# A change to a kernel

A Trainium2 kernel in Tile. Each change is traced through the code before it is run; then its result is given, and at the end why.

## The inputs

From the reference program:

~~~python
kernel_name = 'mk_conv_preact_d2_conv_nchw96_fb47f2'
~~~

The reference program's inputs, by name, type and shape:

~~~text
x: float32 [8, 96, 128, 128]
L0_conv_W_is: float32 [384, 96, 1, 3]
L0_conv_b_is: float32 [384]
L0_conv_W_ss: float32 [384, 96, 3]
L0_conv_b_ss: float32 [384]
L1_conv_dec_filters: float32 [384, 1, 6, 6]
L1_conv_rec_w: float32 [96, 4, 6, 6]
L1_conv_ln_w: float32 [96]
L1_conv_ln_b: float32 [96]
L1_conv_se_w1: float32 [18, 288]
L1_conv_se_b1: float32 [18]
L1_conv_se_w2: float32 [288, 18]
L1_conv_se_b2: float32 [288]
L1_conv_in_proj_w: float32 [384, 96]
L1_conv_conv_w: float32 [192, 1, 3, 3]
L1_conv_conv_b: float32 [192]
L1_conv_x_proj_w: float32 [4, 38, 192]
L1_conv_dt_w: float32 [4, 192, 6]
L1_conv_dt_b: float32 [4, 192]
L1_conv_A_logs: float32 [768, 16]
L1_conv_Ds: float32 [768]
L1_conv_out_norm_w: float32 [192]
L1_conv_out_norm_b: float32 [192]
L1_conv_out_proj_w: float32 [96, 192]
~~~

## The kernel

This version passes the check below. Parts that the changes do not touch are left out, as marked.

~~~python
from contextlib import ExitStack
import concourse.bass as bass
import concourse.tile as tile
from concourse import mybir
from concourse._compat import with_exitstack
F32 = mybir.dt.float32
AF = mybir.ActivationFunctionType
ALU = mybir.AluOpType
AX = mybir.AxisListType
PSUM = bass.MemoryType.PSUM
DRAM = bass.MemoryType.DRAM
B, C, H, W = 8, 96, 128, 128
H2, W2 = H // 2, W // 2
L = H2 * W2
DI = 192
NS = 16
NG = 3
# ... lines 18 to 28 stand in the diff
    mv = small.tile([C, B, 2], F32, name=f"mv_{tag}")
    for b in range(B):
# ... lines 31 to 44 left out
    nc.scalar.activation(std, gv_ps, AF.Sqrt, bias=eps[:C])
# ... lines 46 to 48 left out
def forward_kernel(ctx: ExitStack, tc: tile.TileContext, i, out):
# ... lines 50 to 57 left out
    u_d = per_image("u_d", [2, DI, L])
    sz_d = per_image("sz_d", [DI, L])
    bc_d = per_image("bc_d", [4, 2 * NS, L])
    dt_d = per_image("dt_d", [128, L])
    yf_d = per_image("yf_d", [128, 3, L])
    y_d = per_image("y_d", [2, DI, L])
# ... lines 64 to 69 left out
    with ExitStack() as s:
        wp = s.enter_context(tc.tile_pool(name="l0w", bufs=1))
        blk = s.enter_context(tc.tile_pool(name="l0blk", bufs=2))
# ... lines 73 to 81 left out
        def place(lanes, chunk, src):
            for m in range(3):
                nc.sync.dma_start(wq[lanes, chunk, m, 0:96], src[:, m, :])
                nc.sync.dma_start(wq[lanes, chunk, m, 96:128], src[:, 3, 32 * m:32 * m + 32])
# ... lines 86 to 105 left out
            xb = blk.tile([128, B, RB * W], F32, name="xb")
# ... lines 107 to 111 left out
        with tc.tile_pool(name="gn0ps", bufs=2, space=PSUM) as ps:
# ... lines 113 to 125 left out
        ps = s.enter_context(tc.tile_pool(name="l0ps", bufs=2, space=PSUM))
        for k in range(NBLK):
            rows = slice(k * RB, (k + 1) * RB)
            xb = blk.tile([128, B, RB * W], F32, name="xb")
# ... lines 130 to 183 left out
        with tc.tile_pool(name="gn1ps", bufs=2, space=PSUM) as pn:
# ... lines 185 to 193 left out
    with ExitStack() as s:
        wp = s.enter_context(tc.tile_pool(name="bw", bufs=1))
# ... lines 196 to 206 left out
        with tc.tile_pool(name="setup", bufs=1) as su, tc.tile_pool(name="setps", bufs=1, space=PSUM) as sps:
# ... lines 208 to 214 left out
            wl = su.tile([128, 2, NG, 3, 3, 4], F32, name="wl")
# ... lines 216 to 241 left out
            wl = su.tile([128, 2, NG, 3, 3, 4], F32, name="wl2")
# ... lines 243 to 263 left out
            w0 = su.tile([C, 2 * DI], F32, name="w0")
# ... lines 265 to 276 left out
            nc.sync.dma_start(cwb, i["conv_w"].unsqueeze(0).to_broadcast([C + 1, 9, DI]))
            nc.vector.tensor_tensor(wc[:, :, 0:DI], cwb, w1n[:, 0:DI].unsqueeze(1).to_broadcast([C + 1, 9, DI]), ALU.mult)
            cb = su.tile([C + 1, DI], F32, name="cb")
            nc.sync.dma_start(cb[C:C + 1, :], i["conv_b"].rearrange("d o -> o d"))
# ... lines 281 to 290 stand in the diff
        xw = wp.tile([128, 2, 2, 128], F32, name="xw")
        nc.vector.memset(xw, 0.0)
        for odr in range(2):
            bc0, dt0 = (0, 64) if odr == 0 else (64, 0)
            for kk in range(2):
                k = odr + 2 * kk
                for part_i, (d0, m) in enumerate(((0, 128), (128, 64))):
# ... lines 298 to 304 left out
        ident = wp.tile([128, 128], F32, name="ident")
        nc.sync.dma_start(ident, i["ident"])
        dtrow = [64, 0, 96, 32]
        dw = wp.tile([128, 2, 3, 128], F32, name="dw")
# ... lines 309 to 313 left out
        av = wp.tile([128, 2, 3, NS], F32, name="av")
        for k in range(4):
            r, p, h0 = dtrow[k], k // 2, k % 2
            nc.sync.dma_start(onecol[r + 6:r + 7, h0:h0 + 1], one)
            for q in range(3):
                ds = slice(64 * ((q + h0) % 3), 64 * ((q + h0) % 3) + 64)
                hs = slice(64 * h0, 64 * h0 + 64)
# ... lines 321 to 326 stand in the diff
        on = wp.tile([128, 128], F32, name="on")
        nc.vector.memset(on, 1.0 / DI)
        ceny = wp.tile([128, 2, DI], F32, name="ceny")
        nc.vector.memset(ceny, 0.0)
        for part_i, (d0, m) in enumerate(parts):
            nc.sync.dma_start(ceny[0:m, part_i, d0:d0 + m], i["ident"][0:m, 0:m])
        nc.vector.tensor_scalar_add(ceny, ceny, -1.0 / DI)
        dsk = wp.tile([128, 2, 4], F32, name="dsk")
        dsum = wp.tile([128, 2], F32, name="dsum")
        onw = wp.tile([128, 2, 2], F32, name="onw")
        wo = wp.tile([128, 2, C], F32, name="wo")
        wow = wp.tile([128, 2, 2, C], F32, name="wow")
        for part_i, (d0, m) in enumerate(parts):
# ... lines 340 to 362 left out
        nc.vector.tensor_scalar_mul(b2n, b2n, -1.0)
        xps = [wp.tile([C + 1, 18, W2 + 2], F32, name=f"xp{t}") for t in range(2)]
# ... lines 365 to 373 stand in the diff
        pinned = {}
        seen = [len(tc.nc.cur_bb.bb.instructions)]
        def pin():
            traced = tc.nc.cur_bb.bb.instructions
            for ins in traced[seen[0]:]:
                prev = pinned.get(ins.engine)
                if prev is not None:
                    tc.add_manual_dep(ins, prev.name, mybir.DependencyInfo(
                        mybir.DependencyClass.NoSync, mybir.DependencyReason.DATA), reason="order of the slots")
# ... lines 383 to 389 stand in the diff
            def advance(self, now):
                self.at = now
                self.next = next(self.gen, None)
                if self.next is None:
# ... lines 394 to 402 stand in the diff
            moved = True
# ... lines 404 to 410 stand in the diff
                            continue
                        for r in job.take:
                            free[r] -= 1
                        job.started = True
                        job.advance(now[0] - 99)
                        job.at = now[0] - 99
                    while not job.done:
                        eng, us, wait, take, give = job.next
                        if eng not in engines or now[0] < job.at + wait or not takes(take):
# ... lines 420 to 423 left out
                        for r in take:
                            free[r] -= 1
                        held = give
                        job.advance(now[0])
                        for r in held:
                            free[r] += 1
# ... lines 430 to 437 stand in the diff
        EARLY, LATE = ("SP", "PE", "ACT"), ("DVE", "POOL")
        BANK, SHORT, NONE = ("bank",), ("short",), ()
        def hasten(job):
            if not job.done:
                job.due, job.rank = min(job.due, now[0]), -1e9
                for a in job.after:
                    hasten(a)
        def drain(until):
            for job in until:
                hasten(job)
            jobs.sort(key=lambda j: j.rank)
            while not all(j.done for j in until):
                big = dict(SP=1e9, PE=1e9, ACT=1e9, DVE=1e9, POOL=1e9)
                write(dict(big), EARLY, big)
                write(dict(big), LATE, big)
                now[0] += 1
                pin()
        def analysis(b, begin, end):
            part = io.tile([96, GW, H2 // 16], F32, name="part")
            llss, us, made, was = {}, {}, {}, {}
            NJ = H2 // 16
            def due(j, o=0.0):
                return begin + (end - begin) * (j + o) / (NJ + 1)
            def bands(j, g):
                yield "SP", 0, 0, NONE, NONE
                if g % 3 == 0:
                    llss[j, g // 3] = short("lls")
# ... lines 465 to 471 stand in the diff
                for px in range(2):
                    yield "ACT", 1.15, (3 if px == 0 else 0), (("ph",) if px == 0 else NONE), (("raw",) if px else NONE)
                    if px == 0:
                        ph = io.tile([128, 9, W2 + 2], F32, name="ph")
                    p = slice(64 * px, 64 * px + 64)
                    nc.scalar.activation(ph[p, :, 1:W2 + 1], raw[p, :, px::2], AF.Identity,
                                         scale=scr[p, g, b:b + 1], bias=bir[p, g, b:b + 1])
# ... lines 479 to 493 left out
            def norm(j, oy):
                yield "PE", 1.72, 1, BANK, NONE
                pm = ps.tile([C, 512], F32, name="pm", tag="mm")
                for hf in range(2):
                    nc.tensor.matmul(pm, cen[:, hf, oy, :], llss[j, hf][0:C], start=(hf == 0), stop=(hf == 1))
                yield "ACT", 0.6, 1, NONE, NONE
                sq = short("sq")
                nc.scalar.activation(sq[0:C], pm, AF.Square)
                yield "DVE", 0.68, 0, NONE, BANK
                xc = short("xc")
                nc.vector.tensor_copy(xc[0:C], pm)
                yield "PE", 0.86, 1, BANK, NONE
                pv = ps.tile([C, 512], F32, name="pv", tag="mm")
                nc.tensor.matmul(pv, om, sq[0:C], start=True, stop=True)
                yield "ACT", 1.25, 1, NONE, NONE
                nc.scalar.activation(pv, pv, AF.Ln, bias=eps[:C])
                nc.scalar.activation(pv, pv, AF.Exp, scale=-0.5)
                yield "DVE", 0.8, 0, NONE, BANK
                xp, other = xps[j % 2], xps[(j + 1) % 2]
                x3, v3 = (t.rearrange("p (r w) -> p r w", w=W2) for t in (xc[0:C], pv))
                nc.vector.tensor_mul(xp[0:C, 1 + oy:17 + oy:2, 1:W2 + 1], x3, v3)
                r, k, inside = (0, 0, j > 0) if oy == 0 else (17, 7, j < NJ - 1)
                nc.gpsimd.memset(xp[C:C + 1, r, 1:W2 + 1], 1.0 if inside else 0.0)
                if inside:
                    nc.vector.tensor_mul(other[0:C, 17 - r, 1:W2 + 1], x3[:, k], v3[:, k])
                else:
                    nc.gpsimd.memset(xp[0:C, r, :], 0.0)
# ... lines 521 to 529 left out
            def project(j, part_i):
                d0, m = parts[part_i]
                xp, r = xps[j // 2 % 2], j % 2 * 8
                pc = None
                for t0 in range(0, 9, 3):
                    yield "PE", 2.6, (1 if t0 == 0 else 0), (BANK if t0 == 0 else NONE), NONE
                    if t0 == 0:
                        pc = ps.tile([128, 8, W2], F32, name="pc", tag="mm")
                    for tap in range(t0, t0 + 3):
                        ty, tx = divmod(tap, 3)
                        nc.tensor.matmul(pc, wc[:, tap, d0:d0 + 128], xp[:, r + ty:r + ty + 8, tx:tx + W2],
                                         start=(tap == 0), stop=(tap == 8))
# ... lines 542 to 548 stand in the diff
                if part_i == 1:
                    yield "SP", 0, 0, NONE, NONE
                    nc.sync.dma_start(sz_d[b][128:192, 512 * j:512 * j + 512], u[64:128])
            def gate(j):
                yield "PE", 0.86, 1, BANK, NONE
                pz = ps.tile([128, 8, W2], F32, name="pz", tag="mm")
# ... lines 555 to 559 left out
            def x_proj(odr, rhs, at):
                bp, dp = (slice(0, 64), slice(64, 128)) if odr == 0 else (slice(64, 128), slice(0, 64))
                yield "PE", 1.72, 1, BANK, NONE
                px = ps.tile([128, 512], F32, name="px", tag="mm")
                for part_i, (d0, m) in enumerate(parts):
                    nc.tensor.matmul(px, xw[0:m, odr, part_i, :], rhs[part_i], start=(part_i == 0), stop=(part_i == 1))
                yield "ACT", 0.68, 1, NONE, BANK
                bcs = short("bcs")
                nc.scalar.activation(bcs, px, AF.Identity, bias=onecol[:, odr:odr + 1])
                yield "ACT", 1.0, 0, NONE, NONE
# ... lines 570 to 590 stand in the diff
                nc.vector.tensor_reduce(pooled, part, AX.X, ALU.add)
                yield "PE", 0.9, 1, BANK, NONE
                p1 = ps.tile([18, 1], F32, name="p1", tag="mm")
                for g in range(GW):
                    nc.tensor.matmul(p1, w1[:, g, :], pooled[:, g:g + 1], start=(g == 0), stop=(g == GW - 1))
                yield "ACT", 0.25, 1, NONE, BANK
                hs = io.tile([18, 1], F32, name="hs")
                nc.scalar.activation(hs, p1, AF.Relu, bias=b1)
                for g in range(GW):
# ... lines 600 to 603 left out
                    at = attn[:, g, b:b + 1]
                    nc.scalar.activation(at, p2, AF.Exp, scale=-1.0, bias=b2n[:, g:g + 1])
                    nc.scalar.activation(at, at, AF.Ln, bias=1.0)
                    nc.scalar.activation(at, at, AF.Exp, scale=-1.0)
            def put(at, gen, **more):
                return add(at, gen, urgent=60, **more)
            ends, last_bands = [], []
            normed, rows, old = {}, {}, []
# ... lines 612 to 618 stand in the diff
                gt = put(at(0.2), gate(j), after=normed[j // 2], take=SHORT * 2, give=SHORT * 2)
# ... lines 620 to 630 stand in the diff
                bd = []
                for g in range(GW):
                    bd.append(put(due(j, 0.16 * g), bands(j, g), after=[bd[g - g % 3]] if g % 3 else [],
                                  take=SHORT * (1 if g % 3 else 2) + ("raw", "wa"), give=SHORT))
                last_bands.extend(bd)
# ... lines 636 to 642 stand in the diff
                conv(2 * j)
            conv(2 * NJ - 1)
            return ends, put(due(NJ), attention(), after=last_bands)
        def synthesis(b, begin, end, after):
# ... lines 647 to 654 left out
            def block(g, j):
                cs = slice(16 * g, 16 * g + 16)
                yield "SP", 0, 0, NONE, NONE
                ph = (io.tile([128, 9, W2 + 2], F32, name="ph").rearrange("p r w -> p (r w)")
# ... lines 659 to 662 left out
                if j == H2 // 16 - 1:
                    nc.gpsimd.memset(ph[:, 8, :], 0.0)
                for oy in range(2):
                    m0, m1 = max(8 * j - 1 + oy, 0), min(8 * j + 8 + oy, H2 // 2)
                    t = m0 - (8 * j - 1 + oy)
                    p = 64 * oy
# ... lines 669 to 675 stand in the diff
                pd = None
                for k, ty in enumerate((0, 1)):
                    yield "PE", 2.6, (3 if k == 0 else 0), (BANK if k == 0 else NONE), NONE
                    if k == 0:
                        pd = ps.tile([128, 8, W2], F32, name="pd", tag="mm")
# ... lines 681 to 693 left out
            done, wt = [], {}
            for g in range(GW):
                at = lambda j: begin + (end - begin) * (nb * g + j) / (nb * GW)
                wt[g] = add(at(-2), weights(g), after=[*after, *(done[-2 * nb:-nb] if g > 1 else [])])
                for j in range(nb):
                    done.append(add(at(j), block(g, j), after=[*after, wt[g]], take=("raw", "ph"), give=("raw",)))
            return done
# ... lines 701 to 752 stand in the diff
                yield "SP", 0, 1, NONE, NONE
                nc.sync.dma_start(ll_d[b][:, o], lo[0:C])
# ... lines 755 to 799 stand in the diff
                                      bc_d[b][2 * p + h0, 2 * n0:2 * n0 + 2 * GN, c * CH:c * CH + CH].unsqueeze(0)
# ... lines 801 to 839 stand in the diff
        def y_out(b, c, q, y):
            yield "PE", 0.7, 1, BANK, NONE
            pt = ps.tile([128, CH], F32, name="pt", tag="mm")
            for t in range(CH // 128):
                nc.tensor.matmul(pt[:, 128 * t:128 * t + 128], y[:, 128 * t:128 * t + 128], ident,
                                 is_transpose=True, skip_group_check=True, start=(t == 0),
                                 stop=(t == CH // 128 - 1))
            yield "ACT", 0.92, 1, NONE, NONE
            nc.scalar.copy(y[0:64], pt[0:64])
# ... lines 849 to 965 stand in the diff
    import numpy as np
    a = {k: np.asarray(v) for k, v in inp.items()}
# ... lines 968 to 1018 left out
~~~

## The check

Each version is built for the chip and then run in the instruction-level simulator with its race detector on. The run must end, and the outputs must be finite and agree with the reference within bounds. A version can fail by a data race, a semaphore race, a deadlock, NaN or inf, wrong values, a read of memory that it has not written, or a refusal by the build. The simulator fills memory that was never written with NaN and refuses most reads of bytes that still belong to an earlier tile. Tile gives a tile its slot at its first write; tiles of one tag take their slots in the order in which the code first writes them, while other ready work may be reordered; a deadlock over slots is found when the kernel is built. The race detector takes semaphore waits and drains, with what follows from them, as order. Queue order serves between TensorE's matmuls and transposes, except in the row-tile case below; on another engine it does not order a compute instruction's write after an earlier compute instruction's read, whatever the distance. It also counts as data races, when nothing orders them, two engines on one PSUM bank and 32-partition quadrant, reads included; two matmuls from different row tiles of one tiling mode into one bank and quadrant; and two Pool instructions in which different Q7 cores both read or both write the same 16 partitions, the cores being counted from each operand's start partition. A wait on an engine's compute instruction covers its earlier compute instructions. Most reads of SBUF or PSUM bytes last written under another tensor's name are refused, padding included.

## Change 1, to the kernel above

~~~diff
--- before.py
+++ after.py
@@ -18,11 +18,11 @@
 RB = 4
 NBLK = H // RB
 GW = 6
-HALF = 32
+TURN = 16
 CH = 512
 NCHK = L // CH
 GN = 2
-NSHORT = 12
+NSHORT = 10
 GN_EPS = 1e-5
 LN_EPS = 1e-5
 def group_norm_affine(nc, small, psum, gmat, eps, stats, scale, bias, tag):
@@ -281,10 +281,10 @@
             nc.vector.tensor_add(wc[C:C + 1, 4, 0:DI], wc[C:C + 1, 4, 0:DI], cb[C:C + 1, :])
         sg = s.enter_context(tc.tile_pool(name="bsg", bufs=NSHORT))
         io = s.enter_context(tc.tile_pool(name="bio", bufs=2))
-        bcp = s.enter_context(tc.tile_pool(name="bbc", bufs=3))
+        bcp = s.enter_context(tc.tile_pool(name="bbc", bufs=6))
         sp = s.enter_context(tc.tile_pool(name="bs", bufs=2))
-        psh = s.enter_context(tc.tile_pool(name="bpsh", bufs=3, space=PSUM))
-        psy = s.enter_context(tc.tile_pool(name="bpsy", bufs=1, space=PSUM))
+        psh = s.enter_context(tc.tile_pool(name="bpsh", bufs=2, space=PSUM))
+        psy = s.enter_context(tc.tile_pool(name="bpsy", bufs=2, space=PSUM))
         ps = s.enter_context(tc.tile_pool(name="bps", bufs=2, space=PSUM))
         def short(name):
             return sg.tile([128, 512], F32, name=name, tag="short")
@@ -321,6 +321,7 @@
                 nc.sync.dma_start(dw[r:r + 6, p, q, hs], i["dt_wT"][k, :, ds])
                 nc.sync.dma_start(dw[r + 6:r + 7, p, q, hs], i["dt_b"][k, ds, :].rearrange("d o -> o d"))
                 nc.sync.dma_start(av[hs, p, q, :], i["A_logs"][k, ds, :])
+        nc.vector.tensor_scalar_max(av, av, -60.0)
         nc.scalar.activation(av, av, AF.Exp)
         nc.vector.tensor_scalar_mul(av, av, -1.0)
         parts = ((0, 128), (128, 64))
@@ -365,9 +366,9 @@
         for t in xps:
             nc.vector.memset(t, 0.0)
             nc.vector.memset(t[C:C + 1, :, 1:W2 + 1], 1.0)
-        turn_u = wp.tile([128, W2, HALF], F32, name="turn_u")
-        turn_y = wp.tile([128, H2, HALF], F32, name="turn_y")
-        turn_r = wp.tile([128, H2, HALF], F32, name="turn_r")
+        turn_u = wp.tile([128, W2, TURN], F32, name="turn_u")
+        turn_y = wp.tile([128, H2, TURN], F32, name="turn_y")
+        turn_r = wp.tile([128, H2, TURN], F32, name="turn_r")
         tc.no_sync_barrier()
         nc.scalar.preload_act_table_set("natural_log_exp_and_others")
         tc.no_sync_barrier()
@@ -383,7 +384,8 @@
                 pinned[ins.engine] = ins
             seen[0] = len(traced)
         class Job:
-            def __init__(self, due, gen, after=(), take=(), give=(), urgent=0):
+            def __init__(self, due, gen, after=(), take=(), give=(), urgent=0, slot=-1):
+                self.slot = slot
                 self.due, self.rank, self.gen, self.after = due, due - urgent, gen, list(after)
                 self.take, self.give = take, give
                 self.started, self.done, self.at = False, False, 0
@@ -394,9 +396,9 @@
                     self.done = True
                     for r in self.give:
                         free[r] += 1
-        free = dict(bank=2, short=NSHORT, raw=3, ph=2, wa=2)
+        free = dict(bank=2, short=NSHORT, raw=2, ph=2, wa=2, yf=2, dl=5)
         jobs = []
-        now = [0]
+        now, at_slot = [0], [-1]
         def takes(names):
             return all(free[r] >= names.count(r) for r in names)
         def write(left, engines, full):
@@ -404,7 +406,7 @@
             while moved:
                 moved = False
                 for job in list(jobs):
-                    if job.due > now[0] or not all(a.done and a.at < now[0] for a in job.after):
+                    if job.due > now[0] or job.slot > at_slot[0] or not all(a.done and a.at < now[0] for a in job.after):
                         continue
                     if not job.started:
                         if not takes(job.take):
@@ -430,8 +432,8 @@
                         moved = True
                     if job.done:
                         jobs.remove(job)
-        def add(due, gen, after=(), take=(), give=(), urgent=0):
-            job = Job(due, gen, after, take, give, urgent)
+        def add(due, gen, after=(), take=(), give=(), urgent=0, slot=-1):
+            job = Job(due, gen, after, take, give, urgent, slot)
             jobs.append(job)
             jobs.sort(key=lambda j: j.rank)
             return job
@@ -465,7 +467,7 @@
                 lls = llss[j, g // 3]
                 wa = io.tile([128, 6, 128], F32, name="wa")
                 nc.sync.dma_start(wa.rearrange("p t c -> p (t c)"), wa_d[:, 6 * 128 * g:6 * 128 * g + 6 * 128])
-                raw = io.tile([128, 9, W], F32, name="raw", bufs=3)
+                raw = io.tile([128, 9, W], F32, name="raw")
                 for px in range(2):
                     nc.sync.dma_start(raw[64 * px:64 * px + 64],
                                       x1_d[b, g, :, :, 8 * j:8 * j + 9, :].rearrange("q c t w -> (q c) t w"))
@@ -542,7 +544,7 @@
                 yield from silu(pc.rearrange("p r w -> p (r w)"), f"u{j}{part_i}")
                 u = made[f"u{j}{part_i}"]
                 yield "ACT", 1.45, 1, NONE, NONE
-                hl = 8 * j % HALF
+                hl = 8 * j % TURN
                 turn = (turn_u if part_i == 0 else turn_r)[0:m, :, hl:hl + 8]
                 nc.scalar.copy(turn.rearrange("p w h -> p h w"), u[0:m].rearrange("p (h w) -> p h w", w=W2))
                 nc.scalar.dma_start(u_d[b][0, d0:d0 + m, 512 * j:512 * j + 512], u[0:m])
@@ -570,21 +572,22 @@
                 for dst, src in ((bc_d[b][odr], bcs[bp.start:bp.start + 32]),
                                  (bc_d[b][odr + 2], bcs[bp.start + 32:bp.start + 64]),
                                  (dt_d[b][dp], bcs[dp])):
-                    nc.scalar.dma_start(at(dst), src if odr == 0 else src.rearrange("p (w h) -> p w h", h=HALF))
+                    nc.scalar.dma_start(at(dst), src if odr == 0 else src.rearrange("p (w h) -> p w h", h=TURN))
             def rows_done(j):
                 yield from x_proj(0, [made.pop(f"u{j}0"), made.pop(f"u{j}1")[0:64]],
                                   lambda d: d[:, 512 * j:512 * j + 512])
-            def columns(half, c):
-                nw = 512 // HALF
+            def columns(part, c):
+                nw = 512 // TURN
                 yield from x_proj(
                     1, [turn_u[:, nw * c:nw * c + nw, :].rearrange("p w h -> p (w h)"),
                         turn_r[0:64, nw * c:nw * c + nw, :].rearrange("p w h -> p (w h)")],
-                    lambda d: d.rearrange("r (w h) -> r w h", h=H2)[:, nw * c:nw * c + nw, HALF * half:HALF * half + HALF])
-            def turned(half):
+                    lambda d: d.rearrange("r (w h) -> r w h", h=H2)[:, nw * c:nw * c + nw, TURN * part:TURN * part + TURN])
+            def turned(part):
                 yield "ACT", 0.68, 1, NONE, NONE
-                dst = u_d[b][1].rearrange("d (w h) -> d w h", h=H2)[:, :, HALF * half:HALF * half + HALF]
+                dst = u_d[b][1].rearrange("d (w h) -> d w h", h=H2)[:, :, TURN * part:TURN * part + TURN]
                 nc.scalar.dma_start(dst[0:128], turn_u)
                 nc.scalar.dma_start(dst[128:192], turn_r[0:64])
+                yield "SP", 0, 8, NONE, NONE
             def attention():
                 yield "DVE", 0.15, 1, NONE, NONE
                 pooled = io.tile([96, GW], F32, name="pooled")
@@ -612,7 +615,7 @@
             def conv(j):
                 nonlocal old
                 at = lambda o: due(j // 2 + 1, 0.5 * (j % 2) + 0.5 * o + 0.25)
-                first = list(old) if j % 4 == 0 else []
+                first = list(old) if j % 2 == 0 else []
                 seen = [*normed[j // 2], *(normed[j // 2 + 1] if j % 2 and j // 2 + 1 < NJ else [])]
                 pr = [put(at(0.3 * q), project(j, q), after=[*seen, *first], take=SHORT * 2, give=SHORT)
                       for q in range(2)]
@@ -620,11 +623,11 @@
                 rd = put(at(0.6), rows_done(j), after=pr, take=SHORT, give=SHORT * 3)
                 rows[j] = [*pr, gt]
                 ends.extend([*pr, gt, rd])
-                if j % 4 == 3:
-                    group = [p for t in range(j - 3, j + 1) for p in rows[t]]
-                    td = put(at(0.65), turned(j // 4), after=group)
-                    cl = [put(at(0.7 + 0.1 * c), columns(j // 4, c), after=group, take=SHORT, give=SHORT)
-                          for c in range(4)]
+                if j % 2:
+                    group = [*rows[j - 1], *rows[j]]
+                    td = put(at(0.62), turned(j // 2), after=group)
+                    cl = [put(at(0.65 + 0.1 * c), columns(j // 2, c), after=group, take=SHORT, give=SHORT)
+                          for c in range(2)]
                     old = [td, *cl]
                     ends.extend(old)
             for j in range(NJ):
@@ -636,7 +639,7 @@
                 before = [t for k in (2 * j - 4, 2 * j - 3) for t in rows.get(k, ())]
                 n0 = put(due(j + 1), norm(j, 0), after=[*bd, *before, *(normed[j - 1] if j else [])],
                          take=SHORT * 2, give=SHORT * 2)
-                n1 = put(due(j + 1, 0.05), norm(j, 1), after=[*bd, *before, n0] , take=SHORT * 2, give=SHORT * 4)
+                n1 = put(due(j + 1, 0.05), norm(j, 1), after=[*bd, *before, n0, *rows.get(2 * j - 2, ())], take=SHORT * 2, give=SHORT * 4)
                 normed[j] = [n0, n1]
                 if j > 0:
                     conv(2 * j - 1)
@@ -669,7 +672,7 @@
                     nc.sync.dma_start(ph[p:p + 48, t:t + m1 - m0].rearrange("p r w -> p (r w)"),
                                       hi_d[b][g, 48 - 48 * oy:96 - 48 * oy, m0 * W2:m1 * W2])
                     nc.sync.dma_start(ph[p + 48:p + 64, t:t + m1 - m0], llv[:, m0:m1, 1 - oy, :])
-                xr = io.tile([128, 9, W], F32, name="raw", bufs=3)[0:64, 0:8]
+                xr = io.tile([128, 9, W], F32, name="raw")[0:64, 0:8]
                 for k in range(2):
                     nc.sync.dma_start(xr[32 * k:32 * k + 32], x1_d[b, g, 2 - 2 * k:4 - 2 * k, :, 8 * j + k:8 * j + k + 8, :]
                                       .rearrange("q c t w -> (q c) t w"))
@@ -701,52 +704,53 @@
         def output(b, begin, end, after):
             def block(j):
                 o = slice(512 * j, 512 * j + 512)
-                yz, sq, zt, uo = [], [], [], []
-                yield "SP", 0, 0, NONE, NONE
+                ys, zs = [], []
+                t, u = None, None
                 for part_i, (d0, m) in enumerate(parts):
-                    yr, yk, u, z = short("yr"), short("yk"), short("uo"), short("zo")
-                    nc.sync.dma_start(yr[0:m], y_d[b][0, d0:d0 + m, o])
-                    nc.sync.dma_start(yk[0:m], y_d[b][1, d0:d0 + m, o])
+                    yield "SP", 0, (1 if part_i else 0), NONE, NONE
+                    if part_i == 0:
+                        t, u = short("t"), short("uo")
+                    y, z = short("ysum"), short("zo")
+                    nc.sync.dma_start(y[0:m], y_d[b][0, d0:d0 + m, o])
+                    nc.sync.dma_start(t[0:m], y_d[b][1, d0:d0 + m, o])
                     nc.sync.dma_start(u[0:m], u_d[b][0, d0:d0 + m, o])
                     nc.sync.dma_start(z[0:m], sz_d[b][d0:d0 + m, o])
-                    yz.append(yr), sq.append(yk), zt.append(z), uo.append(u)
-                for part_i, (d0, m) in enumerate(parts):
-                    yield "POOL", 1.3, (3 if part_i == 0 else 0), NONE, NONE
-                    nc.gpsimd.tensor_add(yz[part_i][0:m], yz[part_i][0:m], sq[part_i][0:m])
-                for part_i, (d0, m) in enumerate(parts):
+                    ys.append(y), zs.append(z)
+                    yield "POOL", 1.3, 3, NONE, NONE
+                    nc.gpsimd.tensor_add(y[0:m], y[0:m], t[0:m])
                     yield "DVE", 1.0, 1, NONE, NONE
-                    u, yr = uo[part_i], yz[part_i]
-                    nc.vector.scalar_tensor_tensor(yr[0:m], u[0:m], dsum[0:m, part_i:part_i + 1], yr[0:m],
+                    nc.vector.scalar_tensor_tensor(y[0:m], u[0:m], dsum[0:m, part_i:part_i + 1], y[0:m],
                                                    ALU.mult, ALU.add)
+                sq, g = (t, ys[1]), (u, ys[0])
                 for part_i, (d0, m) in enumerate(parts):
                     yield "PE", 1.72, 1, BANK, NONE
                     pf = ps.tile([m, 512], F32, name="pf", tag="mm")
                     for k_i, (_, k) in enumerate(parts):
-                        nc.tensor.matmul(pf, ceny[0:k, k_i, d0:d0 + m], yz[k_i][0:k],
+                        nc.tensor.matmul(pf, ceny[0:k, k_i, d0:d0 + m], ys[k_i][0:k],
                                          start=(k_i == 0), stop=(k_i == 1))
                     yield "ACT", 0.6, 1, NONE, NONE
                     nc.scalar.activation(sq[part_i][0:m], pf, AF.Square)
                     yield "DVE", 0.68, 0, NONE, BANK
-                    nc.vector.tensor_mul(uo[part_i][0:m], pf, zt[part_i][0:m])
-                yield "PE", 1.72, 1, BANK, SHORT * 2
+                    nc.vector.tensor_mul(g[part_i][0:m], pf, zs[part_i][0:m])
+                yield "PE", 1.72, 1, BANK, NONE
                 pv = ps.tile([C, 512], F32, name="pv", tag="mm")
                 for part_i, (d0, m) in enumerate(parts):
                     nc.tensor.matmul(pv, on[0:m, 0:C], sq[part_i][0:m], start=(part_i == 0), stop=(part_i == 1))
                 yield "ACT", 1.3, 1, NONE, BANK
-                rs, lo = yz
+                rs, lo = sq
                 nc.scalar.activation(rs[0:C], pv, AF.Ln, bias=eps[:C])
                 nc.scalar.activation(rs[0:C], rs[0:C], AF.Exp, scale=-0.5)
                 yield "PE", 1.72, 0, BANK, NONE
                 po = ps.tile([C, 512], F32, name="po", tag="mm")
                 for part_i, (d0, m) in enumerate(parts):
-                    nc.tensor.matmul(po, wow[0:m, part_i, 0, :], uo[part_i][0:m],
+                    nc.tensor.matmul(po, wow[0:m, part_i, 0, :], g[part_i][0:m],
                                      start=(part_i == 0), stop=(part_i == 1))
                 yield "DVE", 0.68, 1, NONE, BANK
                 nc.vector.tensor_mul(lo[0:C], po, rs[0:C])
                 yield "PE", 1.72, 1, BANK, NONE
                 pq = ps.tile([C, 512], F32, name="pq", tag="mm")
                 for part_i, (d0, m) in enumerate(parts):
-                    nc.tensor.matmul(pq, wow[0:m, part_i, 1, :], zt[part_i][0:m],
+                    nc.tensor.matmul(pq, wow[0:m, part_i, 1, :], zs[part_i][0:m],
                                      start=(part_i == 0), stop=(part_i == 1))
                 yield "DVE", 0.68, 1, NONE, BANK
                 nc.vector.tensor_add(lo[0:C], pq, lo[0:C])
@@ -755,45 +759,76 @@
             done = []
             for j in range(L // 512):
                 done.append(add(begin + (end - begin) * j / (L // 512), block(j), after=[*after, *done[-1:]],
-                                take=SHORT * 8, give=SHORT * 6))
+                                take=SHORT * 6, give=SHORT * 6))
             return done
         order = [(p, c) for p in range(2) for c in (range(NCHK) if p == 0 else reversed(range(NCHK)))]
         chunks = [(b, p, c) for b in range(B) for p, c in order]
-        NBC = NS // GN
-        SLOTS = 3 * NBC
+        PASS = NS // GN // 2
+        SLOTS = 6 * PASS
         IMAGE = SLOTS * len(order)
         total = SLOTS * len(chunks)
-        inputs = {}
-        def delta(ci, due, after):
+        NBLOCKS = 2 * PASS * len(chunks)
+        def place(s):
+            ci, slot = divmod(s, SLOTS)
+            r, q, k = slot // (3 * PASS), slot // PASS % 3, slot % PASS
+            return ci, r, q, 2 * PASS * ci + PASS * r + k, GN * (PASS * r + k)
+        def edges(ci):
+            return (0, CH - 1) if chunks[ci][1] == 0 else (CH - 1, 0)
+        def is_first(ci):
+            return ci % NCHK == 0
+        def is_last(ci):
+            return ci % NCHK == NCHK - 1
+        inputs, carries, dts = {}, {}, {}
+        def load_dt(ci):
+            b, p, c = chunks[ci]
+            yield "SP", 0, 0, NONE, NONE
+            dts[ci] = sp.tile([128, CH], F32, name="dt")
+            nc.sync.dma_start(dts[ci], dt_d[b][:, c * CH:(c + 1) * CH])
+        def softplus(ci, q):
             b, p, c = chunks[ci]
             cs = slice(c * CH, (c + 1) * CH)
-            dt = sp.tile([128, CH], F32, name="dt")
-            du = sp.tile([128, 3, CH], F32, name="du")
-            dl = sp.tile([128, 3, CH], F32, name="dl")
-            def load():
-                yield "SP", 0, 0, NONE, NONE
-                nc.sync.dma_start(dt, dt_d[b][:, cs])
-                nc.sync.dma_start(du[0:64], u_d[b][0, :, cs].rearrange("(q d) l -> d q l", d=64))
-                nc.sync.dma_start(du[64:128, 0:2], u_d[b][1, 64:192, cs].rearrange("(q d) l -> d q l", d=64))
-                nc.sync.dma_start(du[64:128, 2], u_d[b][1, 0:64, cs])
-            def softplus(q):
-                yield "PE", 0.86, 1, BANK, NONE
-                pt = ps.tile([128, CH], F32, name="pt", tag="mm")
-                nc.tensor.matmul(pt, dw[:, p, q, :], dt, start=True, stop=True)
-                yield "ACT", 1.85, 1, NONE, NONE
-                nc.scalar.activation(dl[:, q], pt, AF.Abs)
-                nc.scalar.activation(dl[:, q], dl[:, q], AF.Exp, scale=-1.0)
-                nc.scalar.activation(dl[:, q], dl[:, q], AF.Ln, bias=1.0)
-                yield "DVE", 0.68, 0, NONE, BANK
-                nc.vector.scalar_tensor_tensor(dl[:, q], pt, 0.0, dl[:, q], ALU.max, ALU.add)
-                yield "POOL", 1.28, 1, NONE, NONE
-                nc.gpsimd.tensor_mul(du[:, q], du[:, q], dl[:, q])
-            ld = add(due, load(), after, urgent=1000)
-            return dl, du, [add(due + 4 + 4 * q, softplus(q), [ld], urgent=1000) for q in range(3)]
-        bcts, xbs, das, pys = {}, {}, {}, {}
+            yield "SP", 0, 0, NONE, NONE
+            du = sp.tile([128, CH], F32, name="du", bufs=5)
+            qc = (q + 1) % 3
+            nc.sync.dma_start(du[0:64], u_d[b][0, 64 * q:64 * q + 64, cs])
+            nc.sync.dma_start(du[64:128], u_d[b][1, 64 * qc:64 * qc + 64, cs])
+            yield "PE", 0.86, 4, BANK, NONE
+            pt = ps.tile([128, CH], F32, name="pt", tag="mm")
+            nc.tensor.matmul(pt, dw[:, p, q, :], dts[ci], start=True, stop=True)
+            yield "ACT", 1.85, 1, NONE, NONE
+            dl = sp.tile([128, CH], F32, name="dl", bufs=5)
+            nc.scalar.activation(dl, pt, AF.Abs)
+            nc.scalar.activation(dl, dl, AF.Exp, scale=-1.0)
+            nc.scalar.activation(dl, dl, AF.Ln, bias=1.0)
+            yield "DVE", 0.68, 0, NONE, BANK
+            nc.vector.scalar_tensor_tensor(dl, pt, 0.0, dl, ALU.max, ALU.add)
+            yield "POOL", 1.28, 1, NONE, NONE
+            nc.gpsimd.tensor_mul(du, du, dl)
+            inputs[ci, q] = [dl, du, None]
+        def border(ci, q):
+            b, p, c = chunks[ci]
+            e0 = edges(ci)[0]
+            yield "ACT", 0.25, 1, NONE, NONE
+            dl = inputs[ci, q][0]
+            if not is_first(ci):
+                ac = inputs[ci, q][2] = sp.tile([128, NS], F32, name="ac", bufs=6)
+                nc.scalar.activation(ac, av[:, p, q, :], AF.Exp, scale=dl[:, e0:e0 + 1])
+            yield "POOL", 0.4, 0, NONE, NONE
+            if not is_first(ci):
+                nc.gpsimd.tensor_mul(ac, ac, carries[b, p][:, q, :])
+            nc.gpsimd.memset(dl[:, e0:e0 + 1], 1e30)
+        ready = {}
+        def prepare(ci, q, after=()):
+            start = {0: 3, 1: 8, 2: 2 * PASS * 2 + 1}[q] + SLOTS * (ci - 1)
+            sf = add(now0[0] + start, softplus(ci, q), [*after, dt_job[ci]], take=("dl",), urgent=1000)
+            at = SLOTS * (ci - 1) + 3 * PASS + PASS * (q + 1) + 1
+            ready[ci, q] = add(now0[0] + at, border(ci, q), [sf], urgent=1500, slot=at if ci else -1)
+        bcts, xbs, das, pys, sums, parts_y = {}, {}, {}, {}, {}, {}
         def load_bc(k):
-            if k < NBC * len(chunks):
-                (b, p, c), n0 = chunks[k // NBC], GN * (k % NBC)
+            if k < NBLOCKS:
+                (b, p, c), n0 = chunks[k // (2 * PASS)], GN * (k % (2 * PASS))
+                if not all(j.done for j in analysed[b][0]):
+                    drain(analysed[b][0])
                 bct = bcts[k] = bcp.tile([128, 2 * GN, CH], F32, name="bct")
                 for h0 in range(2):
                     nc.sync.dma_start(bct[64 * h0:64 * h0 + 64],
@@ -801,39 +836,50 @@
                                       .to_broadcast([64, 2 * GN, CH]))
         def product(s):
             if s < total:
-                if not all(j.done for j in inputs[s // SLOTS][2]):
-                    drain(inputs[s // SLOTS][2])
+                ci, r, q, k, n0 = place(s)
+                if not ready[ci, q].done:
+                    drain([ready[ci, q]])
+                dl, du, ac = inputs[ci, q]
                 xb = xbs[s] = sp.tile([128, GN, CH], F32, name="xb", bufs=5)
-                nc.gpsimd.tensor_mul(xb, inputs[s // SLOTS][1][:, s % 3, :].unsqueeze(1).to_broadcast([128, GN, CH]),
-                                     bcts[s // 3][:, 0:GN])
-        def decay(i):
-            s, j = divmod(i, GN)
+                nc.gpsimd.tensor_mul(xb, du.unsqueeze(1).to_broadcast([128, GN, CH]), bcts[k][:, 0:GN])
+                if ac is not None:
+                    e0 = edges(ci)[0]
+                    nc.gpsimd.tensor_add(xb[:, :, e0], xb[:, :, e0], ac[:, n0:n0 + GN])
+        def decay(s):
             if s < total:
-                (b, p, c), q, n = chunks[s // SLOTS], s % 3, GN * (s % SLOTS // 3) + j
-                da = das[i] = psh.tile([128, CH], F32, name="da")
-                nc.scalar.activation(da, inputs[s // SLOTS][0][:, q, :], AF.Exp, scale=av[:, p, q, n:n + 1])
-        def scan(s, j, carry):
-            (b, p, c), q, n = chunks[s // SLOTS], s % 3, GN * (s % SLOTS // 3) + j
-            st = 1 if p == 0 else -1
-            da, xb = das[GN * s + j], xbs[s]
-            h = xb[:, j] if by_pool(s) else da
-            nc.vector.tensor_tensor_scan(h[:, ::st], da[:, ::st], xb[:, j, ::st],
-                                         0.0 if carry is None else carry[:, q, n:n + 1], ALU.mult, ALU.add)
+                ci, r, q, k, n0 = place(s)
+                p = chunks[ci][1]
+                da = das[s] = psh.tile([128, GN, CH], F32, name="da")
+                for j in range(GN):
+                    nc.scalar.activation(da[:, j], inputs[ci, q][0], AF.Exp, scale=av[:, p, q, n0 + j:n0 + j + 1])
         def by_pool(s):
-            return s % 6 == 0
-        sums = {}
+            return s % (3 * PASS) in (0, PASS)
+        def scan(s):
+            st = 1 if chunks[s // SLOTS][1] == 0 else -1
+            da, xb, h = (t.rearrange("p j l -> p (j l)")[:, ::st]
+                         for t in (das[s], xbs[s], xbs[s] if by_pool(s) else das[s]))
+            nc.vector.tensor_tensor_scan(h, da, xb, 0.0, ALU.mult, ALU.add)
         def add_up(s):
-            if s in sums:
-                hc, n0 = sums.pop(s)
-                if n0 == 0:
-                    pys[s // SLOTS, s % 3] = psy.tile([128, CH], F32, name=f"py{s % 3}")
-                py = pys[s // SLOTS, s % 3]
-                for j in range(GN):
-                    for t in range(CH // 128):
-                        nc.tensor.matmul(py[:, 128 * t:128 * t + 128], hc[:, j, 128 * t:128 * t + 128],
-                                         ident, is_transpose=True, skip_group_check=True,
-                                         start=(n0 + j == 0 and t == 0),
-                                         stop=(n0 + j == NS - 1 and t == CH // 128 - 1))
+            if s not in sums:
+                return
+            hc = sums.pop(s)
+            ci, r, q, k, n0 = place(s)
+            key = ci, r, q
+            start = key not in pys
+            if start:
+                pys[key] = psy.tile([128, CH], F32, name="py")
+            for j in range(GN):
+                for t in range(CH // 128):
+                    nc.tensor.matmul(pys[key][:, 128 * t:128 * t + 128], hc[:, j, 128 * t:128 * t + 128],
+                                     ident, is_transpose=True, skip_group_check=True,
+                                     start=(start and j == 0 and t == 0),
+                                     stop=(s % PASS == PASS - 1 and j == GN - 1 and t == CH // 128 - 1))
+            if r == 1 and s % PASS == PASS - 2:
+                for y in parts_y.pop((ci, q)):
+                    nc.tensor.matmul(pys[key], ident, y, start=False, stop=False, skip_group_check=True)
+                if chunks[ci][1] == 1:
+                    free["yf"] += 1
+        stored, back, quarter, turns, flushed, ys = {}, {}, [], [], [], []
         def y_store(b, c, q, y):
             yield "ACT", 0.34, 0, NONE, NONE
             nc.scalar.dma_start(yf_d[b][:, q, c * CH:(c + 1) * CH], y)
@@ -849,117 +895,122 @@
             nc.scalar.dma_start(y_d[b][0, 64 * q:64 * q + 64, c * CH:(c + 1) * CH], y[0:64])
             yield "ACT", 1.05, 0, NONE, BANK
             turn = (turn_y[64:128], turn_r[64:128], turn_y[0:64])[q]
-            wl = CH // H2 * c % HALF
+            wl = CH // H2 * c % TURN
             nc.scalar.copy(turn[:, :, wl:wl + CH // H2].rearrange("d h w -> d w h"),
                            pt[64:128].rearrange("p (w h) -> p w h", h=H2))
         def flush(b, c):
             yield "ACT", 0.68, 1, NONE, NONE
             w0 = CH // H2 * c
-            dst = y_d[b][1].rearrange("d (h w) -> d h w", w=W2)[:, :, w0:w0 + HALF]
+            dst = y_d[b][1].rearrange("d (h w) -> d h w", w=W2)[:, :, w0:w0 + TURN]
             nc.scalar.dma_start(dst[0:128], turn_y)
             nc.scalar.dma_start(dst[128:192], turn_r[64:128])
+            yield "SP", 0, 8, NONE, NONE
         def forward_sum(ci, b, c, q):
             yield "SP", 0, 0, NONE, NONE
             yf = sp.tile([128, CH], F32, name="yf")
             nc.sync.dma_start(yf, yf_d[b][:, q, c * CH:(c + 1) * CH])
-            yield "PE", 0.86, 4, NONE, NONE
-            nc.tensor.matmul(pys[ci, q], ident, yf, start=False, stop=False, skip_group_check=True)
-        ends, att = analysis(0, 0, 0)
-        inputs[0] = delta(0, 0, ends)
-        drain([*ends, att, *inputs[0][2]])
-        analysed = {0: (ends, att)}
-        turns, outs = [], []
-        for k in range(2):
-            load_bc(k)
-        for s in range(3):
-            product(s)
-        for i in range(2):
-            decay(i)
-        stored, back, half, turns, flushed, ys = {}, {}, [], [], [], []
+            parts_y.setdefault((ci, q), []).append(yf)
         def evacuate(s):
-            b, p, c = chunks[(s - 1) // SLOTS]
-            q, ci = (s - 1) % 3, (s - 1) // SLOTS
-            if p == 1 and not back[ci][q].done:
-                drain([back[ci][q]])
-            users = [y for y in ys[-3:-2] if not y.done]
+            ci, r, q, _, _ = place(s)
+            b, p, c = chunks[ci]
+            py = pys.pop((ci, r, q))
+            if r == 0:
+                y = sp.tile([128, CH], F32, name="half", bufs=3)
+                nc.scalar.copy(y, py)
+                parts_y.setdefault((ci, q), []).append(y)
+                return
+            users = [y for y in ys[-2:-1] if not y.done]
             if users:
                 drain(users)
-            y = sp.tile([128, CH], F32, name="y", bufs=3)
-            nc.scalar.copy(y, pys.pop((ci, q)))
+            y = sp.tile([128, CH], F32, name="y", bufs=2)
+            nc.scalar.copy(y, py)
             if p == 0:
                 stored[b, c, q] = add(now[0], y_store(b, c, q, y), urgent=2000)
                 ys.append(stored[b, c, q])
                 return
-            half.append(add(now[0], y_out(b, c, q, y), after=flushed[-1:], urgent=2000))
-            turns.append(half[-1])
-            ys.append(half[-1])
-            if q == 2 and c % (NCHK // 2) == 0:
-                flushed.append(add(now[0], flush(b, c), after=list(half), urgent=2000))
+            quarter.append(add(now[0], y_out(b, c, q, y), after=flushed[-1:], urgent=2000))
+            turns.append(quarter[-1])
+            ys.append(quarter[-1])
+            if q == 2 and c * CH // H2 % TURN == 0:
+                flushed.append(add(now[0], flush(b, c), after=list(quarter), urgent=2000))
                 turns.append(flushed[-1])
-                half.clear()
+                quarter.clear()
+        now0, dt_job = [0], {}
+        ends, att = analysis(0, 0, 0)
+        dt_job[0] = add(0, load_dt(0), ends, urgent=1000)
+        for q in range(3):
+            prepare(0, q, ends)
+            hasten(ready[0, q])
+        drain([*ends, att, *(ready[0, q] for q in range(3))])
+        analysed = {0: (ends, att)}
+        for k in range(6):
+            load_bc(k)
+        for s in range(3):
+            product(s)
+        decay(0)
+        now0[0] = now[0]
         for s in range(total):
-            ci, slot = divmod(s, SLOTS)
+            at_slot[0] = s
+            ci, r, q, kb, n0 = place(s)
             b, p, c = chunks[ci]
-            step = ci % len(order)
-            first, last = step % NCHK == 0, step % NCHK == NCHK - 1
-            q, n0 = slot % 3, GN * (slot // 3)
             if by_pool(s - 2):
                 add_up(s - 2)
             if not by_pool(s - 1):
                 add_up(s - 1)
-            if s and (slot - 1) % SLOTS >= SLOTS - 3:
-                evacuate(s)
-            if q == 0:
-                load_bc(s // 3 + 2)
+            if s and not by_pool(s - 1) and not is_last((s - 1) // SLOTS):
+                pc, _, pq, _, pn = place(s - 1)
+                nc.scalar.copy(carries[chunks[pc][0], chunks[pc][1]][:, pq, pn:pn + GN], das[s - 1][:, :, edges(pc)[1]])
+            das.pop(s - 1, None)
+            decay(s + 1)
+            if s and s % PASS == 0:
+                evacuate(s - 1)
+            slot, step = s % SLOTS, ci % len(order)
             if slot == 0:
                 if step == 0:
                     if b > 0:
-                        outs = output(b - 1, now[0] + 4, now[0] + 0.2 * IMAGE, turns)
+                        outs = output(b - 1, now[0] + 4, now[0] + 0.25 * IMAGE, turns)
                         synthesis(b - 1, now[0] + 0.2 * IMAGE, now[0] + 0.97 * IMAGE, [*outs, analysed[b - 1][1]])
                     turns = []
                     if b + 1 < B:
-                        analysed[b + 1] = analysis(b + 1, now[0] + 4, now[0] + 0.82 * IMAGE)
+                        analysed[b + 1] = analysis(b + 1, now[0] + 4, now[0] + 0.76 * IMAGE)
+                if is_first(ci):
+                    carries[b, p] = sp.tile([128, 3, NS], F32, name="carry")
                 if ci + 1 < len(chunks):
-                    inputs[ci + 1] = delta(ci + 1, now[0], analysed[b + 1][0] if step + 1 == len(order) else [])
-                if first:
-                    carry = sp.tile([128, 3, NS], F32, name="carry")
+                    after = analysed[b + 1][0] if step + 1 == len(order) else []
+                    now0[0] = now[0] - s
+                    dt_job[ci + 1] = add(now[0], load_dt(ci + 1), after, urgent=1000)
+                    for t in range(3):
+                        prepare(ci + 1, t, after)
                 if p == 1:
-                    bk = back[ci] = []
-                    for t in range(3):
-                        bk.append(add(now[0] + 6 + 4 * t, forward_sum(ci, b, c, t),
-                                      after=[stored[b, c, t], *(bk[t - 2:t - 1] if t > 1 else [])],
-                                      urgent=1000))
+                    back[ci] = [add(now[0] + 8 + PASS * t, forward_sum(ci, b, c, t), after=[stored[b, c, t]],
+                                    take=("yf",), urgent=1000)
+                                for t in range(3)]
+            if p == 1 and r == 1 and slot % PASS == 0 and not back[ci][q].done:
+                drain([back[ci][q]])
             pool = by_pool(s)
-            decay(GN * (s + 1))
-            full = dict(SP=1e9, PE=1.4 if pool else 2.6, ACT=0.7 if pool else 1.9, DVE=0.7, POOL=1.3)
+            full = dict(SP=1e9, PE=1.4 if pool else 2.2, ACT=0.7 if pool else 1.8, DVE=0.7, POOL=1.3)
             left = dict(full)
             write(left, EARLY, full)
-            for j in range(GN):
-                scan(s, j, None if first else carry)
+            scan(s)
             product(s + 3)
-            bct, xb = bcts[s // 3], xbs.pop(s)
-            e = CH - 1 if p == 0 else 0
+            bct, xb = bcts[kb], xbs.pop(s)
             if pool:
-                decay(GN * (s + 1) + 1)
-                if not last:
-                    nc.gpsimd.tensor_copy(carry[:, q, n0:n0 + GN], xb[:, :, e])
+                if not is_last(ci):
+                    nc.gpsimd.tensor_copy(carries[b, p][:, q, n0:n0 + GN], xb[:, :, edges(ci)[1]])
                 nc.gpsimd.tensor_mul(xb, xb, bct[:, GN:2 * GN])
-                hc = xb
+                sums[s] = xb
             else:
-                hc = sp.tile([128, GN, CH], F32, name="hc")
-                for j in range(GN):
-                    da = das.pop(GN * s + j)
-                    nc.vector.tensor_mul(hc[:, j], da, bct[:, GN + j])
-                    if not last:
-                        nc.scalar.copy(carry[:, q, n0 + j:n0 + j + 1], da[:, e:e + 1])
-                    if j == 0:
-                        decay(GN * (s + 1) + 1)
-            sums[s] = hc, n0
+                hc = sums[s] = sp.tile([128, GN, CH], F32, name="hc")
+                nc.vector.tensor_mul(hc, das[s], bct[:, GN:2 * GN])
+            if q == 2:
+                load_bc(kb + 6)
+            if r == 1 and slot % PASS == PASS - 1:
+                free["dl"] += 1
             write(left, LATE, full)
             now[0] += 1
             pin()
         add_up(total - 1)
-        evacuate(total)
+        evacuate(total - 1)
         outs = output(B - 1, now[0], now[0], turns)
         drain(synthesis(B - 1, now[0], now[0], [*outs, analysed[B - 1][1]]))
 def _layouts(inp):
~~~

### Trace

1. Hunks in order.
- Constants: `TURN = 16`, `NSHORT = 10`.
- Pools: `bbc` 6, `bpsh` 2, `bpsy` 2.
- `av` is clamped at -60 before Exp.
- The turn tiles are halved.
- `Job` gains `slot`; `free` gets raw=2, yf=2, dl=5.
- `raw` drops to two buffers.
- `conv`, `columns` and `turned` work in groups of two; `n1` has extra predecessors.
- `output` uses six shorts.
- The chunk loop is rebuilt: slots ordered (r, q, k), `dl`/`du` per q, `border`, one scan over both states, `half` partial sums.
- `y` has two buffers; `flush` covers 16 columns.

2. PSUM. `da` is `[128, GN, CH]` F32, 4096 bytes, two banks; two buffers take 4 banks. `py` takes 2 and `mm` takes 2, eight in all. Each matmul still writes at most 512 columns. The scan and the `hc` product read two banks in one Vector instruction. The Trainium skill's advanced details page says trn2 allows several PSUM banks in one instruction. The scan has one PSUM input (`da`); `xb` is SBUF.

3. SBUF growth in bytes per partition: bct +24576, shorts -4096, du -2048, dl -2048, half +6144, y -2048, ac +384, turn -12288, raw -4608. The net is +3968. The total cannot be formed because other tiles are left out. Some risk stays here.

4. Does one scan over both states leak state 0 into state 1? `border` sets `dl[:, e0]` to 1e30, so `da` at e0 is exp(av*1e30). The clamp keeps |av| at least e^-60, about 8.8e-27, giving an argument near -8.8e3 or below, hence 0. Ordinary A keeps the argument finite. Forward: flat element 512 is e0 of state 1 and resets. Backward: reading from 1023, e0 = 511 resets state 0. No leak, and 0 times a finite state makes no NaN.

5. Is the carry still right? At e0 the state becomes `xb[e0]`, to which `product` adds `ac * carry`, with ac = exp(av*dl[e0]) taken before the memset. `du*dl` is formed in `softplus`, and `border` comes after that job. Thus du uses the true dl.

6. Carry timing. PASS = 4, SLOTS = 24. For q=0 the last slot is 15; its ACT copy is traced at s=16. `border` for the next chunk has slot 12+4+1 = 17. For q=2 the last slot is 23, copied at s=24, with border at 25. The products that need them come at 24-3 = 21, 25 and 29; each drains `ready` with `at_slot` already at least 17, 21 and 25. The first overwrite of `carry[q=0]` is at s=24, after that border. First chunks skip `ac`, and carry gets a new tile. Closed with margin.

7. `dl` count. Chunk 0 takes 3; chunk 1's q0 and q1 take the other 2; q2 is due at slot 17, after slot 15 returned one. At slot 15 the last decay of q0 (traced at s=14) and its last product (s=12) are already written, so the slot wait looks only backward. At an image's end q0 and q1 take before q2 by rank. No cycle.

8. `bct`. Blocks 0..5 are preloaded. At slot 8 (q=2, kb=0) block 6 is loaded after the last read of block 0. `product(14)` at s=11 needs block 6, loaded three iterations earlier. Slot 10 of an image's last chunk requests the next image's block 0, and `load_bc` drains that analysis first. At slot 23, block 13 replaces block 7. The last loads stop at NBLOCKS.

9. `da`, `xb`, `hc`. `decay(s+1)` comes after the ACT carry copy from `das[s-1]` and after the earlier `hc` multiply, so two buffers rotate. At `product(s+3)` live xb tiles are s-1 (if pool) through s+3: five, the pool's count.

10. `py`. Slot 0 is pool, so its transposes are traced at s=2 before slot 1's, and the start flag falls on slot 0. The evacuation at s=4 follows `add_up(3)`. The next pass starts in the other bank. In r=1, `s % PASS == 2` pops `half` and, for p=1, `yf`. Half for q=2 is evacuated at s=12, popped at s=23. `yf` is drained at slots 12, 16 and 20; its two units return at 15, 19 and 23, so q=2 finds one. `half` holds three tiles until then, and the next chunk's first write is at its slot 4. A KeyError or missing part does not arise.

11. `y`: `ys[-2:-1]` is the user two back, matching two buffers. The turn tile holds c odd then c even in the backward order (8 columns each); flush occurs at even c with w0 = 8c, six y_out jobs collected. `output` receives the last flush because evacuation precedes the step-0 block.

12. Analysis. Row blocks j and j+1 fill hl 0 and 8; `columns` has nw = 32 and c in 0..1, covering 64. Does `norm(j,1)` overwrite row 0 of the other xp before `project(2j-2)` reads it? The new `rows.get(2j-2)` holds it back; that project depends on `normed[j-1]`, so no cycle. Shorts: four pairs of lls hold 8, leaving the 2 that `n0` takes; `n1` then returns 4. With u tiles of one conv plus three lls pairs, 8 are held and `rows_done` needs 1. It moves.

13. `output`: t, u, y0, z0, y1, z1 make six. t and u are reloaded for part 1 after part 0's readers. `sq[1] = ys[1]` and `g[1] = ys[0]` are written after the second `pf` has read both. `rs = t` is written after pv; `lo = ys[1]` after pv. pq reads zs intact. Rows beyond 64 of part 1 are never read.

14. Raw and ph: bands hold raw and wait for ph; ph holders proceed with banks only as far as printed. The middle of `block` is left out.

15. Weighing. The riskiest access is the single scan across two states and banks, closed by the 1e30 edge with `ac * carry` added in `product`. Residual doubt lies in the unprinted SBUF total and in the unshown lines of the job scheduler. The forecast is that the version passes.

Verdict before the run: it passes the check (chance of passing: 75 in 100).

### Result

The version passed the check.

## Why change 1 passed

A near version produced NaN or inf:

~~~text
NonfiniteError: bc_d2_94 has 32768 nan elements, 25%
~~~

From that version to this one (the hunks that bear on the fault; 9 others are left out):

~~~diff
--- before.py
+++ after.py
@@ -820,11 +821,13 @@
         def prepare(ci, q, after=()):
             start = {0: 3, 1: 8, 2: 2 * PASS * 2 + 1}[q] + SLOTS * (ci - 1)
-            sf = add(now0[0] + start, softplus(ci, q), [*after, dt_job[ci]], urgent=1000)
+            sf = add(now0[0] + start, softplus(ci, q), [*after, dt_job[ci]], take=("dl",), urgent=1000)
             at = SLOTS * (ci - 1) + 3 * PASS + PASS * (q + 1) + 1
-            ready[ci, q] = add(now0[0] + at, border(ci, q), [sf], urgent=1500)
+            ready[ci, q] = add(now0[0] + at, border(ci, q), [sf], urgent=1500, slot=at if ci else -1)
         bcts, xbs, das, pys, sums, parts_y = {}, {}, {}, {}, {}, {}
         def load_bc(k):
             if k < NBLOCKS:
                 (b, p, c), n0 = chunks[k // (2 * PASS)], GN * (k % (2 * PASS))
+                if not all(j.done for j in analysed[b][0]):
+                    drain(analysed[b][0])
                 bct = bcts[k] = bcp.tile([128, 2 * GN, CH], F32, name="bct")
                 for h0 in range(2):
@@ -967,5 +973,5 @@
                     turns = []
                     if b + 1 < B:
-                        analysed[b + 1] = analysis(b + 1, now[0] + 4, now[0] + 0.82 * IMAGE)
+                        analysed[b + 1] = analysis(b + 1, now[0] + 4, now[0] + 0.76 * IMAGE)
                 if is_first(ci):
                     carries[b, p] = sp.tile([128, 3, NS], F32, name="carry")
~~~

The new prefetch runs six blocks ahead through `load_bc(kb + 6)`. In an image's last chunk, slot 10 has q = 2 and k = 2, so it asks for block 0 of the next image. The old code asked for it at slot 18. `bc_d` of that image is written only by the `rows_done` and `columns` jobs. Tile orders accesses as they are traced, so a load traced before those writes reads unwritten memory. `if not all(j.done for j in analysed[b][0]):` with `drain(analysed[b][0])` forces these jobs to be traced first; their list `ends` holds `rd` and `cl`.

The near version lacked that check. Its message counts 32768 NaN at 25%, hence 131072 elements, which is 64 x 4 x 512, one `bct` half. One missing `TURN` part is 16 of 64 rows in column order, also 25%, so the cause is likely a last group's `columns` not yet written for image 2. The message does not name the instruction.

The change from 0.82 to 0.76 also makes the analysis due earlier, but a due time alone guarantees nothing. The rule comes from the check: never-written memory holds NaN.

The trace in hindsight. The forecast was right. Step 8 decided it: it found the request at slot 10 of an image's last chunk and the drain that answers it. Recounted: the SBUF sum of +3968 bytes, border slots 17, 21 and 25, `dl` returns at 15, 19 and 23, and five live `xb` tiles all hold. Step 15 ranked the two-state scan as riskiest; the near run's message points to the step 8 line instead. Steps 3 and 14 rested on left-out lines, and step 12's count of shorts leaves out those held by `output`; the pass settles the space and deadlock doubts for the build and simulator. A run on a chip is not shown.

To carry over. When a prefetch is deepened across an image boundary, find the first iteration that requests the next image and check that every job writing the DRAM it reads is traced before it. A due time in the job scheduler is not such a guarantee.
